# PSUM bank assignment and step order in the output and expert tail of a raw multi-engine gated cross-attention kernel

A Trainium2 kernel in raw Bass, reviewed for correctness before it was run.

## The reference

~~~python
import numpy as np
import jax
import jax.numpy as jnp
def _softmax(x, axis=-1):
    return jax.nn.softmax(x, axis=axis)
def _gelu(x):
    return jax.nn.gelu(x, approximate=True)
def _silu(x):
    return jax.nn.silu(x)
def _sigmoid(x):
    return jax.nn.sigmoid(x)
def _layernorm(x, axis=-1, eps=1e-05):
    m = jnp.mean(x, axis=axis, keepdims=True)
    v = jnp.var(x, axis=axis, keepdims=True)
    return (x - m) / jnp.sqrt(v + eps)
def _scatter_add(tgt, idx, src, axis=0):
    return tgt.at[idx].add(src)
def _segment_sum(src, seg, n):
    return jax.ops.segment_sum(src, seg, n)
kernel_name = 'mk_flamingo_gated_d1_seqx_r4_15d10f'
def setup_inputs(seed: int=0):
    np.random.seed(seed)
    _w = jnp.asarray
    def _rec_inputs():
        import jax
        import jax.numpy as jnp
        _rk = jax.random.key(seed)
        x = -0.0005207 + 1.001 * jax.random.normal(jax.random.fold_in(_rk, 1), (8, 100, 1024), jnp.float32)
        _lenS = 100 - jax.random.randint(jax.random.fold_in(_rk, 7), (8,), 0, max(1, 100 // 4) + 1, jnp.int32)
        _lenS2 = 361 - jax.random.randint(jax.random.fold_in(_rk, 8), (8,), 0, max(1, 361 // 4) + 1, jnp.int32)
        _ctx_4096P = jax.random.normal(jax.random.fold_in(_rk, 11), (8, 16, 1024), jnp.float32)
        _ctx_4096c = jax.random.dirichlet(jax.random.fold_in(_rk, 511), 0.3 * jnp.ones((16,), jnp.float32), (8, 361))
        _ctx_4096t = jnp.einsum('bsk,bkd->bsd', _ctx_4096c, _ctx_4096P)
        _ctx_4096t = _ctx_4096t * jax.lax.rsqrt(jnp.mean(jnp.square(_ctx_4096t)) + 1e-12) * 0.953939
        ctx_4096 = -0.00010331 + 0.999899 * (_ctx_4096t + 0.3 * jax.random.normal(jax.random.fold_in(_rk, 611), (8, 361, 1024), jnp.float32))
        _g = jax.random.normal(jax.random.fold_in(_rk, 9001), (2, 1), jnp.float32)
        _g = jnp.sign(_g) * jnp.maximum(jnp.abs(_g), 1.0) + (_g == 0) * 1.0
        g_xattn = _g[0]
        g_ffn = _g[1]
        return (x, ctx_4096, g_xattn, g_ffn)
    x, ctx_4096, g_xattn, g_ffn = _rec_inputs()
    def _L0_xattn_setup():
        import jax, jax.numpy as jnp
        import numpy as np
        HEADS = 32
        KV_HEADS = 8
        HEAD_DIM = 128
        EPS = 1e-06
        def rms_norm(x, w):
            var = jnp.mean(jnp.square(x.astype(jnp.float32)), axis=-1, keepdims=True)
            return (x.astype(jnp.float32) * jax.lax.rsqrt(var + EPS)).astype(x.dtype) * w
        key = jax.random.key(seed)
        ks = jax.random.split(key, 6)
        bsz, n_lat, seq, hidden = (8, 64, 1024, 1024)
        return {'latents': jax.random.normal(ks[0], (bsz, n_lat, hidden), jnp.float32), 'context': jax.random.normal(ks[1], (bsz, seq, hidden), jnp.float32), 'Wq': jax.random.normal(ks[2], (hidden, HEADS * HEAD_DIM), jnp.float32) * 0.02, 'Wk': jax.random.normal(ks[3], (hidden, KV_HEADS * HEAD_DIM), jnp.float32) * 0.02, 'Wv': jax.random.normal(ks[4], (hidden, KV_HEADS * HEAD_DIM), jnp.float32) * 0.02, 'Wo': jax.random.normal(ks[5], (HEADS * HEAD_DIM, hidden), jnp.float32) * 0.02, 'q_norm_w': jnp.ones((HEAD_DIM,), jnp.float32), 'k_norm_w': jnp.ones((HEAD_DIM,), jnp.float32)}
    _L0_xattn_all = _L0_xattn_setup()
    _L0_xattn_in = {k: v for k, v in _L0_xattn_all.items() if k in ('Wq', 'Wk', 'Wv', 'Wo', 'q_norm_w', 'k_norm_w')}
    del _L0_xattn_all
    def _L0_ffn_setup():
        import jax, jax.numpy as jnp
        import numpy as np
        B_, S, D = (4, 1024, 1024)
        E, R, O = (8, 16, 1024)
        TOP_K = 2
        SCALING = 8.0 / R
        key = jax.random.key(seed)
        ks = jax.random.split(key, 5)
        x = jax.random.normal(ks[0], (B_, S, D), dtype=jnp.float32)
        router_w = jax.random.normal(ks[1], (E, D), dtype=jnp.float32) * (1.0 / np.sqrt(D))
        router_b = jax.random.normal(ks[2], (E,), dtype=jnp.float32) * 0.01
        A = jax.random.normal(ks[3], (E, R, D), dtype=jnp.float32) * (1.0 / np.sqrt(D))
        Bm = jax.random.normal(ks[4], (E, O, R), dtype=jnp.float32) * 0.02
        return {'x': x, 'router_w': router_w, 'router_b': router_b, 'A': A, 'Bm': Bm}
    _L0_ffn_all = _L0_ffn_setup()
    _L0_ffn_in = {k: v for k, v in _L0_ffn_all.items() if k in ('router_w', 'router_b', 'A', 'Bm')}
    del _L0_ffn_all
    return {'x': x, 'ctx_4096': ctx_4096, 'g_xattn': g_xattn, 'g_ffn': g_ffn, 'L0_xattn_Wq': _L0_xattn_in['Wq'], 'L0_xattn_Wk': _L0_xattn_in['Wk'], 'L0_xattn_Wv': _L0_xattn_in['Wv'], 'L0_xattn_Wo': _L0_xattn_in['Wo'], 'L0_xattn_q_norm_w': _L0_xattn_in['q_norm_w'], 'L0_xattn_k_norm_w': _L0_xattn_in['k_norm_w'], 'L0_ffn_router_w': _L0_ffn_in['router_w'], 'L0_ffn_router_b': _L0_ffn_in['router_b'], 'L0_ffn_A': _L0_ffn_in['A'], 'L0_ffn_Bm': _L0_ffn_in['Bm']}
def reference(x, ctx_4096, g_xattn, g_ffn, L0_xattn_Wq, L0_xattn_Wk, L0_xattn_Wv, L0_xattn_Wo, L0_xattn_q_norm_w, L0_xattn_k_norm_w, L0_ffn_router_w, L0_ffn_router_b, L0_ffn_A, L0_ffn_Bm):
    import jax
    import jax.numpy as jnp
    def _L0_xattn_ref(latents, context, Wq, Wk, Wv, Wo, q_norm_w, k_norm_w):
        import jax, jax.numpy as jnp
        import numpy as np
        HEADS = 32
        KV_HEADS = 8
        HEAD_DIM = 128
        EPS = 1e-06
        def rms_norm(x, w):
            var = jnp.mean(jnp.square(x.astype(jnp.float32)), axis=-1, keepdims=True)
            return (x.astype(jnp.float32) * jax.lax.rsqrt(var + EPS)).astype(x.dtype) * w
        bsz, q_len, hidden = latents.shape
        kv = jnp.concatenate([context, latents], axis=1)
        kv_len = kv.shape[1]
        groups = HEADS // KV_HEADS
        q = (latents @ Wq).reshape(bsz, q_len, HEADS, HEAD_DIM).transpose(0, 2, 1, 3)
        k = (kv @ Wk).reshape(bsz, kv_len, KV_HEADS, HEAD_DIM).transpose(0, 2, 1, 3)
        v = (kv @ Wv).reshape(bsz, kv_len, KV_HEADS, HEAD_DIM).transpose(0, 2, 1, 3)
        q = rms_norm(q, q_norm_w)
        k = rms_norm(k, k_norm_w)
        qg = q.reshape(bsz, KV_HEADS, groups, q_len, HEAD_DIM)
        scale = 1.0 / np.sqrt(HEAD_DIM)
        scores = jnp.einsum('bhgqd,bhkd->bhgqk', qg, k) * scale
        probs = jax.nn.softmax(scores.astype(jnp.float32), axis=-1).astype(q.dtype)
        out = jnp.einsum('bhgqk,bhkd->bhgqd', probs, v)
        out = out.reshape(bsz, HEADS, q_len, HEAD_DIM).transpose(0, 2, 1, 3)
        out = out.reshape(bsz, q_len, HEADS * HEAD_DIM)
        return out @ Wo
    def _L0_ffn_ref(x, router_w, router_b, A, Bm):
        import jax, jax.numpy as jnp
        import numpy as np
        B_, S, D = (4, 1024, 1024)
        E, R, O = (8, 16, 1024)
        TOP_K = 2
        SCALING = 8.0 / R
        flat = x.reshape(-1, x.shape[-1])
        N = flat.shape[0]
        logits = flat @ router_w.T + router_b
        probs = jax.nn.softmax(logits, axis=-1)
        topv, topi = jax.lax.top_k(probs, TOP_K)
        gates = topv / jnp.sum(topv, axis=-1, keepdims=True)
        w = jnp.zeros((N, E), dtype=flat.dtype).at[jnp.arange(N)[:, None], topi].add(gates)
        h = jnp.einsum('nd,erd->ner', flat, A)
        hw = h * w[:, :, None]
        out = jnp.einsum('ner,eor->no', hw, Bm) * SCALING
        return out.reshape(*x.shape[:-1], O)
    x = x + jnp.tanh(g_xattn[0]) * _L0_xattn_ref(_layernorm(x, axis=-1), ctx_4096, L0_xattn_Wq, L0_xattn_Wk, L0_xattn_Wv, L0_xattn_Wo, L0_xattn_q_norm_w, L0_xattn_k_norm_w)
    x = x + jnp.tanh(g_ffn[0]) * _L0_ffn_ref(_layernorm(x, axis=-1), L0_ffn_router_w, L0_ffn_router_b, L0_ffn_A, L0_ffn_Bm)
    return x
_drawn_inputs = setup_inputs
def setup_inputs(seed=0):
    import zlib
    import numpy as np
    out = dict(_drawn_inputs(seed))
    spreads = {'L0_xattn_q_norm_w': (1.0, 0.6), 'L0_xattn_k_norm_w': (1.0, 0.6)}
    factors = {'L0_ffn_router_b': 8.0}
    for name, (base, spread) in spreads.items():
        noise = np.random.default_rng([zlib.crc32(name.encode()), seed]).standard_normal(out[name].shape)
        drawn = base * np.exp(spread * noise) if base else spread * noise
        out[name] = jnp.asarray(drawn.astype(out[name].dtype))
    for name, factor in factors.items():
        out[name] = (out[name] * factor).astype(out[name].dtype)
    return out
~~~

## The kernel before

This version passed the check below.

Parts that the change does not touch are left out, as marked.

~~~python
from contextlib import ExitStack
import numpy as np
import concourse.bass as bass
from concourse import mybir
F32 = mybir.dt.float32
F32R = mybir.dt.float32r
U32 = mybir.dt.uint32
ACT = mybir.ActivationFunctionType
ALU = mybir.AluOpType
AX = mybir.AxisListType
P = 128
B = 8
NQ = 100
NC = 361
NK = NC + NQ
NKE = NK + NK % 2
D = 1024
C = D // P
HD = 128
H = 32
G = 8
R = H // G
HALVES = 2
GH = G // HALVES
KT = 4
ROWS = [121, 120, 120, NQ]
OFF = [0, 121, 241, NC]
RMAX = max(ROWS)
QW = R * NQ
KW = GH * HD
STAGES = HALVES * B
TH = 2
TB = B // TH
TW = TB * NQ
E = 8
ER = 128
AE = ER + E
RMS_EPS = 1e-6
LN_EPS = 1e-5
SCALING = 8.0 / 16
def build(nc, x, ctxT, Wq, Wkv, Wo, AR, BmT, vecs, rows, out):
    with ExitStack() as ctx:
        def sem(name):
            return ctx.enter_context(nc.semaphore(name))
        def sb(stack, name, shape, dt=F32):
            return stack.enter_context(nc.sbuf_tensor(name, shape, dt))
        xnT_d = nc.dram_tensor("xnT_d", [B, P, C, NQ], F32).ap()
        q_d = nc.dram_tensor("q_d", [G, P, B, QW], F32).ap()
        at_d = nc.dram_tensor("at_d", [STAGES, GH, P, QW], F32).ap()
# ... lines 50 to 146 left out
        ps = [ctx.enter_context(nc.psum_tensor(f"bank{i}", [P, 512], F32)) for i in range(8)]
        BK, BV, BS, BPT, BPV, BKT = 0, 1, (2, 3), (4, 5), 6, 7
# ... lines 149 to 227 left out
        t1_done = sem("t1_done")
        x1_done = sem("x1_done")
        st2_done = sem("st2_done")
        ag2_done = sem("ag2_done")
# ... lines 232 to 243 left out
        wsum_done = sem("wsum_done")
        hw_done = sem("hw_done")
        t3_done = sem("t3_done")
        hwT_done = sem("hwT_done")
        y2_done = sem("y2_done")
        x2_done = sem("x2_done")
        x2_stored = [sem("x2_stored0"), sem("x2_stored1")]
        block = ctx.enter_context(nc.Block())
        def later(n, k):
            return not isinstance(n, int) or n >= k
        def stages(eng, stage):
            stage(0, 0, 0)
            with eng.Fori(1, 6, 2) as s:
                stage(s, 1, 0)
                stage(s + 1, 0, 0)
            stage(7, 1, 0)
            with eng.Fori(8, 13, 2) as s:
                stage(s, 0, 1)
                stage(s + 1, 1, 1)
            stage(14, 0, 1)
            stage(15, 1, 1)
        def projects(s):
            return not isinstance(s, int) or s + 1 < STAGES
        def experts_bank(t):
            return 0 if t > TB and t % 2 else 4
        def bank_user(t):
            return t - 1 if t <= TB else t - 2 if t > TB + 1 else None
        def splits(s, j):
            return not isinstance(s, int) or 4 * s + j + 7 < 4 * STAGES
        def wstage(c):
            flat = kv_raw[:].rearrange("p t k -> p (t k)")
            return flat[:, (c % 2) * 2 * KW:(c % 2 + 1) * 2 * KW]
        def raw_tile(t):
            return kv_raw[:, t, 0:C * ROWS[t]].rearrange("p (c k) -> p c k", c=C)
        @block.sync
        def _(sp):
            sp.dma_start(qkw[:], vecs).then_inc(consts_in, 16)
            sp.dma_start(rowc[:], rows).then_inc(consts_in, 16)
            for b in range(B):
                sp.dma_start(xa[0:NQ, b, :], x[b]).then_inc(x_in[b], 16)
                if b < 2:
                    sp.dma_start(wq_raw[:, b], Wq[b]).then_inc(wq_in[b], 16)
# ... lines 286 to 288 left out
            def queries(g):
                for i in range(R):
                    h = 4 * g + i
                    if isinstance(h, int) and h < H - 2 or not isinstance(h, int):
                        sp.wait_ge(wq_lo_done, h + 1)
                        sp.dma_start(wq_raw[:, i % 2], Wq[h + 2] if isinstance(h, int) else
                                     Wq[bass.ds(h + 2, 1)].rearrange("o p c n -> p (o c) n")).then_inc(wq_in[i % 2], 16)
                    if isinstance(g, int) and g == 0:
# ... lines 297 to 301 left out
                if isinstance(g, int):
                    sp.dma_start(q_d[g], qo[:].rearrange("p b i q -> p b (i q)")).then_inc(qo_stored, 16)
                else:
                    sp.dma_start(q_d[bass.ds(g, 1)].rearrange("o p b q -> p (o b) q"),
                                 qo[:].rearrange("p b i q -> p b (i q)")).then_inc(qo_stored, 16)
            queries(0)
            def load_kv(n, t):
# ... lines 309 to 311 left out
                if t < KT - 1:
                    cols = slice(C * OFF[t], C * (OFF[t] + ROWS[t]))
                    src = ctxT[n % B, :, cols] if isinstance(n, int) else \
                        ctxT[bass.ds(n % B, 1), :, cols].rearrange("o p k -> p (o k)")
                else:
                    src = xnT_d[n % B].rearrange("p c k -> p (c k)") if isinstance(n, int) else \
                        xnT_d[bass.ds(n % B, 1)].rearrange("o p c k -> p (o c k)")
                sp.dma_start(dst, src).then_inc(kv_in[t], 16)
# ... lines 320 to 364 left out
            def stage(s, par, half):
                for j in range(GH):
# ... lines 367 to 377 left out
                    if j + 1 < GH:
                        load_q(s, j + 1, half)
                        if not projects(s):
                            if j == 0:
                                sp.wait_ge(v_proj_done, 4 * STAGES)
                            chunk(0, 0, j, 1)
                            chunk(0, 0, j + 1, 0)
                    elif not projects(s):
                        chunk(0, 0, j, 1)
                        chunk(0, 1, 0, 0)
                    elif projects(s):
                        last_of_half = isinstance(s, int) and s == B - 1
                        load_q(s + 1, 0, 1 if last_of_half else half)
                    if j >= 1:
                        store_attn(s, j - 1)
# ... lines 393 to 400 left out
            def load_x(t):
                sp.dma_start(xr[0:NQ, t % 2], x[t]).then_inc(xr_in[t % 2], 16)
            def store(t):
                sp.wait_ge(x2_done, 2 * t + 2)
                sp.dma_start(out[t], x2[0:NQ, t % 2]).then_inc(x2_stored[t % 2], 16)
            sp.wait_ge(ao_stored[0], 16 * 2 * STAGES)
            sp.wait_ge(ao_stored[1], 16 * 2 * STAGES)
# ... lines 408 to 411 left out
            with sp.Fori(2, G // 2) as gp:
                chunk(0, 1, gp, 0)
                chunk(0, 1, gp, 1)
            for c in range(2 * G):
                t = c // 4
                chunk(1, c // G, c % G // 2, c % 2)
                if c % 4 == 0 and t >= 1:
                    sp.wait_ge(x1_done, 2 * t)
                    load_x(t + 1)
                if c % 4 == 3 and t >= 1:
                    store(t - 1)
            for t in range(TB - 1, B):
                if t + 2 < B:
                    sp.wait_ge(x1_done, 2 * t + 2)
                    load_x(t + 2)
                if t != TB:
                    store(t if t < TB else t - 1)
            store(B - 1)
            sp.wait_ge(x2_stored[0], 16 * B // 2)
            sp.wait_ge(x2_stored[1], 16 * B // 2)
        @block.gpsimd
        def _(pool):
            pool.memset(ident[:], 0.0).then_inc(pool_consts, 1)
            pool.memset(ones[:], 1.0).then_inc(pool_consts, 1)
            pool.memset(mhalf[:], -0.5).then_inc(pool_consts, 1)
            pool.memset(epst[:], RMS_EPS).then_inc(pool_consts, 1)
            pool.wait_ge(pool_consts, 4)
            pool.affine_select(out=ident[:], in_=ident[:], compare_op=ALU.not_equal, fill=1.0, base=0,
                               pattern=[[-1, P]], channel_multiplier=1).then_inc(pool_consts, 1)
            for b in range(B):
                pool.wait_ge(aggr_done, b + 1)
                pool.tensor_scalar(rstd[0:NQ, b, 0:1], mv[0:NQ, b, 1:2], 1.0, LN_EPS, ALU.mult, ALU.add).then_inc(var_done, 1)
# ... lines 444 to 474 left out
        def _(pe):
            def three(o, lh, ll, rh, rl, start, stop):
                pe.matmul(o, lh, rh, start=start, stop=False)
                pe.matmul(o, lh, rl, start=False, stop=False)
                return pe.matmul(o, ll, rh, start=False, stop=stop)
            def first_queries(cs):
                if cs[0] == 0:
# ... lines 482 to 486 left out
                if cs[-1] == C - 1:
                    mm.then_inc(q_done, 1)
            pe.wait_ge(pool_consts, 5)
            for b in range(B):
# ... lines 491 to 493 left out
                for c in range(C):
                    bank = ps[4 + 2 * (b % 2) + c // 4]
                    mm = pe.transpose(bank[:, (c % 4) * NQ:(c % 4 + 1) * NQ], xa[0:NQ, b, c * P:(c + 1) * P],
                                      ident[0:NQ, 0:NQ])
                mm.then_inc(xt_done, 1)
                if b >= TB:
                    first_queries((2 * (b - TB), 2 * (b - TB) + 1))
            def squares(h, th, i):
# ... lines 502 to 504 left out
                for b in range(TB):
                    mm = pe.matmul(ps[4 + i % 2][0:NQ, TB * th + b:TB * th + b + 1],
                                   sq[:, th, b * NQ:(b + 1) * NQ], ones[:], start=True, stop=True)
                mm.then_inc(ss_done, 1)
            def queries(g):
                for i in range(R):
                    h = 4 * g + i
                    pe.wait_ge(wq_lo_done, h + 1)
                    for th in range(TH):
# ... lines 514 to 520 left out
                        for c in range(C):
                            mm = three(o, wq_hi[:, i % 2, c], wq_lo[:, i % 2, c],
                                       xT_hi[:, c, th * TW:(th + 1) * TW], xT_lo[:, c, th * TW:(th + 1) * TW],
                                       c == 0, c == C - 1)
                        mm.then_inc(q_done, 1)
                        if th == 0 and later(h, 1):
                            squares(h - 1, 1, i + 1)
# ... lines 528 to 533 left out
            def chunk_head(th, nh, gp, k, i, first=False, last=False):
# ... lines 535 to 542 left out
                if i == R - 1:
                    mm.then_inc(wo_used, 1)
            def chunk(th, nh, gp, k, first=False, last=False, between=None):
                for i in range(R):
                    chunk_head(th, nh, gp, k, i, first, last)
                    if between and i == R // 2 - 1:
                        between()
            def proj_chunk(s, j, half, n):
# ... lines 551 to 564 left out
                if n == 3:
                    mm.then_inc(k_proj_done, 1)
                if n == 7:
                    mm.then_inc(v_proj_done, 1)
            def turn_keys(u):
                pe.wait_ge(kn_done, u + 1)
# ... lines 571 to 574 left out
                for t in range(KT):
                    r = ROWS[t] + (NKE - NK if t == KT - 1 else 0)
                    mm = pe.transpose(ps[BKT][:, OFF[t]:OFF[t] + r], k_n[0:r, t, :], ident[0:r, 0:r])
                mm.then_inc(kt_done, 1)
            def scores(u, i, last=False):
                if i == 0:
# ... lines 581 to 587 left out
            def turn_probs(u, par, t, last=False):
# ... lines 589 to 595 left out
                for i in range(R):
                    mm = pe.transpose(ps[ptbank(t, last)][0:ROWS[t], i * NQ:(i + 1) * NQ],
                                      pr[0:NQ, par, i, OFF[t]:OFF[t] + ROWS[t]], ident[0:NQ, 0:NQ])
                mm.then_inc(pt_done, 1)
            def values(u, t):
                pe.wait_ge(pT_lo_done, 4 * u + t + 1)
# ... lines 602 to 608 left out
                if t == KT - 1:
                    mm.then_inc(pv_done, 1)
            def slot(s, j, half, attend, project):
                u = 4 * s + j
# ... lines 613 to 661 left out
                new_weights = isinstance(s, int) and s == B - 1 and j == 0
                if not new_weights:
                    c_(0)
                if attend:
                    turn_keys(u)
                if prev:
                    turn_probs(u - 1, par, 0)
                if new_weights:
                    turn_probs(u - 1, par, 1)
                    c_(0)
                c_(1)
                if prev and not new_weights:
                    turn_probs(u - 1, par, 1)
                c_(2)
                if attend:
                    scores(u, 0)
                if prev:
                    values(u - 1, 0)
                    turn_probs(u - 1, par, 2)
                c_(3)
                if attend:
                    scores(u, 1)
                if prev:
                    values(u - 1, 1)
                    turn_probs(u - 1, par, 3)
                if not new_weights:
                    c_(4)
                if attend:
                    scores(u, 2)
                if prev:
                    values(u - 1, 2)
                if not new_weights:
                    c_(5)
                if attend:
                    scores(u, 3)
                if prev:
                    values(u - 1, 3)
                if new_weights:
# ... lines 700 to 703 left out
            pe.wait_ge(qo_done, 2 * H)
            for j in range(KT):
                slot(-1, j, 0, False, True)
            pe.wait_ge(rq_done, H)
            stages(pe, lambda s, par, half: [slot(s, j, half, True, projects(s)) for j in range(GH)])
            last = 4 * STAGES - 1
            for t in range(KT):
                turn_probs(last, 1, t, True)
                chunk_head(0, 0, 3, 1, t, last=True)
                values(last, t)
            def accumulators_free(th, nh):
                m = 2 * (2 * th + nh)
                pe.wait_ge(oT_dve, m)
                pe.wait_ge(oT_act, m)
            def turn_out(t):
                e, prev = experts_bank(t), bank_user(t)
                if t % TB == 0:
                    accumulators_free(t // TB + 1, 0)
                if t and prev is not None:
                    pe.wait_ge(hw_done, prev + 1)
                    pe.wait_ge(hwT_done, prev + 1)
                for c in range(C):
                    mm = pe.transpose(ps[e + c // 4][0:NQ, (c % 4) * P:(c % 4 + 1) * P],
                                      oT[t // TB][:, c, (t % TB) * NQ:(t % TB + 1) * NQ], ident[:])
                mm.then_inc(t1_done, 1)
            def turn_y(t):
                e, prev = experts_bank(t), bank_user(t)
                pe.wait_ge(y_done, t + 1)
                if t and prev is not None:
                    pe.wait_ge(x2_done, 2 * prev + 2)
                for c in range(C):
                    mm = pe.transpose(ps[e + 2 + c // 4][:, (c % 4) * NQ:(c % 4 + 1) * NQ],
                                      y[0:NQ, t % 2, c * P:(c + 1) * P], ident[0:NQ, 0:NQ])
                mm.then_inc(t2_done, 1)
            def low_rank(t):
                pe.wait_ge(yT_done, 2 * t + 2)
                if t == 0:
                    pe.wait_ge(ffn_in, 32)
                pe.wait_ge(x1_done, 2 * t + 2)
                for c in range(C):
                    mm = pe.matmul(ps[experts_bank(t)][0:NQ, 0:AE], yT[:, t % 2, c], ar[:, c],
                                   start=(c == 0), stop=(c == C - 1))
                mm.then_inc(ae_done, 1)
            def turn_h(t):
                pe.wait_ge(hw_done, t + 1)
                pe.transpose(ps[experts_bank(t) + 1][:, 0:NQ], hw[0:NQ], ident[0:NQ, 0:NQ]).then_inc(t3_done, 1)
            def up(t):
                pe.wait_ge(hwT_done, t + 1)
                e = experts_bank(t) + 2
                pe.matmul(ps[e][0:NQ, :], hwT[:], bm[:, 0:512], start=True, stop=True)
                pe.matmul(ps[e + 1][0:NQ, :], hwT[:], bm[:, 512:1024], start=True, stop=True).then_inc(y2_done, 1)
            accumulators_free(0, 1)
            chunk(0, 1, 0, 0, first=True)
            chunk(0, 1, 0, 1)
            with pe.Fori(1, G // 2 - 1) as gp:
                chunk(0, 1, gp, 0)
                chunk(0, 1, gp, 1)
            chunk(0, 1, G // 2 - 1, 0)
            chunk(0, 1, G // 2 - 1, 1, last=True)
            for c in range(2 * G):
                t = c // 4
                if c % G == 0:
                    accumulators_free(1, c // G)
                chunk(1, c // G, c % G // 2, c % 2, first=c % G == 0, last=c % G == G - 1,
                      between=(lambda: up(t - 1)) if c % 4 == 0 and t else None)
                (turn_out, turn_y, low_rank, turn_h)[c % 4](t)
            up(TB - 1)
            a, b = TB, TB + 1
            turn_out(a)
            turn_out(b)
            turn_y(a)
            turn_y(b)
            low_rank(a)
            low_rank(b)
            turn_h(a)
            up(a)
            turn_out(a + 2)
            turn_h(b)
            up(b)
            turn_out(b + 2)
            turn_y(a + 2)
            turn_y(b + 2)
            low_rank(a + 2)
            low_rank(b + 2)
            turn_h(a + 2)
            up(a + 2)
            turn_h(b + 2)
            up(b + 2)
        @block.scalar
        def _(act):
            act.wait_ge(consts_in, 32)
            act.activation(gates_t[:], rowc[:, 0:2], ACT.Tanh).then_inc(tanh_done, 1)
            def wq_split(g, i):
                k, h = i % 2, 4 * g + i
                act.wait_ge(wq_in[k], 16 * (2 * g + i // 2 + 1))
                if later(h, 2):
                    act.wait_ge(q_done, 2 * (h - 2) + 2)
                act.activation(wq_hi[:, k], wq_raw[:, k], ACT.Copy).then_inc(wq_hi_done, 1)
            wq_split(0, 0)
            wq_split(0, 1)
            for b in range(B):
                act.wait_ge(xt_done, b + 1)
                for n in range(2):
# ... lines 807 to 824 left out
            def queries(g):
                for i in range(R):
                    h = 4 * g + i
                    for th in range(TH):
# ... lines 829 to 831 left out
                        act.activation(sq[:, th], ps[2 * (i % 2) + th][:, 0:TW], ACT.Square).then_inc(sq_done, 1)
                    if not isinstance(g, int) or h + 2 < H:
                        wq_split(g, i + 2)
                    if isinstance(g, int) and g == 0:
# ... lines 836 to 866 left out
            def slot(s, j, par, half, attend, project):
                u, v = 4 * s + j, 4 * s + 4 + j
                prev = attend and later(u, 1)
                def p_split(t):
                    act.wait_ge(pt_done, 4 * (u - 1) + t + 1)
                    act.activation(pT_hi[0:ROWS[t], t], ps[ptbank(t, not project)][0:ROWS[t], 0:QW], ACT.Copy).then_inc(pT_hi_done, 1)
                def exps(i):
                    a = 4 * u + i
# ... lines 875 to 923 left out
                if attend and project:
                    exps(1)
                    if prev:
                        p_split(3)
                    exps(2)
                    exps(3)
                if prev:
                    act.wait_ge(pv_done, u)
                    if later(u, 3):
                        act.wait_ge(ao_stored[1 - j % 2], 16 * (2 * s + (-1, 0, 0, 1)[j]))
                    act.activation(ao[:, 1 - j % 2], ps[BPV][:, 0:QW], ACT.Copy).then_inc(ao_done, 1)
                if splits(s, j):
                    kv_split(s + 1 if j == 0 else s + 2, (j + 3) % 4)
                if attend:
                    act.wait_ge(v_raw_done, 4 * s + 4)
                    if prev:
                        act.wait_ge(pv_done, u)
                    act.activation(v_hi[:], v_raw[:, par, :, j * HD:(j + 1) * HD], ACT.Copy).then_inc(v_hi_done, 1)
# ... lines 942 to 954 left out
                act.wait_ge(pt_done, 4 * last + t + 1)
                act.activation(pT_hi[0:ROWS[t], t], ps[ptbank(t, True)][0:ROWS[t], 0:QW], ACT.Copy).then_inc(pT_hi_done, 1)
                if t == 0:
                    chunk_weights(0, 1, 0, 0)
                if t == 1:
                    chunk_heads(0)
            def accumulators(th, nh):
                act.wait_ge(wo_used, 16 * th + 8 * nh + 8)
                for n in (2, 3):
                    act.activation(oT[th][:, 4 * nh + n], ps[n][:, 0:TW], ACT.Copy).then_inc(oT_act, 1)
            def turned_y(t):
                act.wait_ge(t2_done, t + 1)
                if t >= 2:
                    act.wait_ge(ae_done, t - 1)
                for n in range(2):
                    act.activation(yT[:, t % 2, 4 * n:4 * n + 4].rearrange("p c q -> p (c q)"), ps[experts_bank(t) + 2 + n][:, 0:4 * NQ],
                                   ACT.Copy).then_inc(yT_done, 1)
            def exps2(t):
                act.wait_ge(top_done, 2 * t + 2)
                if t >= 1:
                    act.wait_ge(gate_step, 5 * t)
                act.activation(ex[0:NQ], top[0:NQ, 0:2], ACT.Exp, bias=ntop[0:NQ]).then_inc(ex_done, 1)
            def turned_h(t):
                act.wait_ge(t3_done, t + 1)
                if t >= 1:
                    act.wait_ge(y2_done, t)
                act.activation(hwT[:], ps[experts_bank(t) + 1][:, 0:NQ], ACT.Copy).then_inc(hwT_done, 1)
            accumulators(0, 0)
            act.wait_ge(pv_done, last + 1)
            act.wait_ge(ao_stored[1], 16 * (2 * STAGES - 1))
            act.activation(ao[:, 1], ps[BPV][:, 0:QW], ACT.Copy).then_inc(ao_done, 1)
# ... lines 986 to 991 left out
            for c in range(2 * G):
                t, n = c // 4, c + 1
                if c % 4 == 0 and t:
                    turned_h(t - 1)
                if n < 2 * G:
                    chunk_weights(1, n // G, n % G // 2, n % 2)
                if c % 4 == 3:
                    exps2(t)
                if n < 2 * G:
                    chunk_heads(n % 2)
                if c % 4 == 2:
                    turned_y(t)
                if c % G == G - 1:
                    accumulators(1, c // G)
            turned_h(TB - 1)
            for t in (TB, TB + 2):
                turned_y(t)
                turned_y(t + 1)
                exps2(t)
                turned_h(t)
                exps2(t + 1)
                turned_h(t + 1)
        @block.vector
        def _(dve):
            dve.wait_ge(consts_in, 32)
            dve.scalar_tensor_tensor(out=wqk[:], in0=qkw[:, 0:1], scalar=float(HD) ** -0.5, in1=qkw[:, 1:2],
                                     op0=ALU.mult, op1=ALU.mult).then_inc(wqk_done, 1)
            dve.wait_ge(tanh_done, 1)
            dve.tensor_scalar(cffn[:], gates_t[:, 1:2], SCALING, None, ALU.mult).then_inc(cffn_done, 1)
            def wq_split(k, h):
                dve.wait_ge(wq_hi_done, h + 1)
                dve.tensor_tensor(wq_lo[:, k], wq_raw[:, k], wq_hi[:, k], ALU.subtract).then_inc(wq_lo_done, 1)
            def stats(b):
                dve.wait_ge(x_in[b], 16)
                for n in range(2):
                    dve.bn_stats(bn6[0:NQ, b % 2, n], xa[0:NQ, b, n * 512:(n + 1) * 512]).then_inc(stats_done, 1)
                dve.wait_ge(stats_done, 2 * b + 2)
# ... lines 1029 to 1064 left out
            def keep_rms(h, i):
                dve.wait_ge(rqt_done, h + 1)
                dst = rq[0:NQ, h] if isinstance(h, int) else rq[0:NQ, bass.ds(h, 1)].rearrange("p o b -> p (o b)")
                dve.tensor_scalar(dst, rqt[0:NQ, i % R], 1.0, None, ALU.mult).then_inc(rq_done, 1)
            def queries(g):
                for i in range(R):
                    h = 4 * g + i
                    for th in range(TH):
# ... lines 1073 to 1077 left out
                        dve.tensor_scalar(qo[:, TB * th:TB * th + TB, i],
                                          ps[2 * (i % 2) + th][:, 0:TW].rearrange("p (b q) -> p b q", b=TB),
                                          wqk[:], None, ALU.mult).then_inc(qo_done, 1)
                        if th == 0 and later(h, 1):
                            mean_squares(h - 1, i + 3)
# ... lines 1083 to 1113 left out
            def query_scales(s, j, half):
# ... lines 1115 to 1122 left out
                else:
                    src = rq[0:NQ, h0:h0 + R, bass.ds(s - B * half, 1)].rearrange("p h o -> p (h o)")
                dve.tensor_scalar(rqs[0:NQ], src, 1.0, None, ALU.mult).then_inc(rqs_done, 1)
                dve.tensor_scalar(nrq[0:NQ], src, -1.0, None, ALU.mult).then_inc(nrq_done, 1)
            def chunk_weights(th, nh, gp, k):
                m = 16 * th + 8 * nh + 2 * gp + k
# ... lines 1129 to 1137 left out
            def slot(s, j, par, half, attend, project):
# ... lines 1139 to 1144 left out
                def maxima(i):
                    a = 4 * u + i
                    dve.wait_ge(s_done, a + 1)
                    dve.tensor_reduce(mx[0:NQ, i:i + 1], ps[sbank(i, not project)][0:NQ, 0:NK], AX.X, ALU.max).then_inc(mx_done, 1)
                    if i == 0:
                        dve.wait_ge(nrq_done, u + 1)
# ... lines 1151 to 1188 left out
                if attend and project:
# ... lines 1190 to 1198 left out
                    maxima(0)
                    if prev:
                        p_split(2)
                    if new_weights:
# ... lines 1203 to 1205 left out
                    scale(0)
                    if prev:
                        p_split(3)
                if project:
# ... lines 1210 to 1235 left out
                dve.wait_ge(pT_hi_done, 4 * last + t + 1)
                dve.tensor_tensor(pT_lo[0:ROWS[t], t], ps[ptbank(t, True)][0:ROWS[t], 0:QW], pT_hi[0:ROWS[t], t],
                                  ALU.subtract).then_inc(pT_lo_done, 1)
                if t == 0:
                    chunk_weights(0, 1, 0, 0)
                if t == 1:
                    chunk_heads(0, 1, 0, 0)
            def accumulators(th, nh):
                dve.wait_ge(wo_used, 16 * th + 8 * nh + 8)
                for n in (0, 1):
                    dve.tensor_copy(oT[th][:, 4 * nh + n], ps[n][:, 0:TW]).then_inc(oT_dve, 1)
            def residual(t):
                dve.wait_ge(t1_done, t + 1)
                dve.wait_ge(xr_in[t % 2], 16 * (t // 2 + 1))
                for n in range(2):
                    dve.scalar_tensor_tensor(out=x1[0:NQ, t % 3, n * 512:(n + 1) * 512], in0=ps[experts_bank(t) + n][0:NQ, :],
                                             scalar=gates_t[0:NQ, 0:1], in1=xr[0:NQ, t % 2, n * 512:(n + 1) * 512],
                                             op0=ALU.mult, op1=ALU.add).then_inc(x1_done, 1)
                for n in range(2):
                    dve.wait_ge(x1_done, 2 * t + n + 1)
                    dve.bn_stats(bn6[0:NQ, t % 2, n], x1[0:NQ, t % 3, n * 512:(n + 1) * 512]).then_inc(st2_done, 1)
                dve.wait_ge(st2_done, 2 * t + 2)
                dve.bn_aggr(mv[0:NQ, t], bn6[0:NQ, t % 2]).then_inc(ag2_done, 1)
            def norm(t):
                dve.wait_ge(rs2_done, t + 1)
                dve.wait_ge(ag2_done, t + 1)
                if t >= 2:
                    dve.wait_ge(t2_done, t - 1)
                dve.tensor_scalar(y[0:NQ, t % 2], x1[0:NQ, t % 3], mv[0:NQ, t, 0:1], mv2[0:NQ, t, 1:2],
                                  ALU.subtract, ALU.mult).then_inc(y_done, 1)
            def route_top(t):
                dve.wait_ge(ae_done, t + 1)
                dve.tensor_tensor(lg[0:NQ], ps[experts_bank(t)][0:NQ, ER:AE], rowc[0:NQ, 2:2 + E], ALU.add).then_inc(lg_done, 1)
                dve.wait_ge(lg_done, t + 1)
                dve.max(top[0:NQ], lg[0:NQ]).then_inc(top_done, 1)
                dve.wait_ge(top_done, 2 * t + 1)
                dve.max_index(topi[0:NQ], top[0:NQ], lg[0:NQ]).then_inc(topi_done, 1)
                dve.tensor_scalar(ntop[0:NQ], top[0:NQ, 0:1], -1.0, None, ALU.mult).then_inc(top_done, 1)
                dve.wait_ge(topi_done, t + 1)
                dve.tensor_copy(topf[0:NQ], topi[0:NQ, 0:2]).then_inc(topf_done, 1)
            def route_gates(t):
                dve.wait_ge(ex_done, t + 1)
                dve.tensor_reduce(exs[0:NQ], ex[0:NQ], AX.X, ALU.add).then_inc(gate_step, 1)
                dve.wait_ge(gate_step, 5 * t + 1)
                dve.reciprocal(exr[0:NQ], exs[0:NQ]).then_inc(gate_step, 1)
                dve.wait_ge(gate_step, 5 * t + 2)
                dve.tensor_scalar(gt[0:NQ], ex[0:NQ], exr[0:NQ], None, ALU.mult).then_inc(gate_step, 1)
                dve.wait_ge(gate_step, 5 * t + 3)
                dve.wait_ge(topf_done, t + 1)
# ... lines 1285 to 1289 left out
                dve.tensor_tensor(we[0:NQ], wa[0:NQ], wb[0:NQ], ALU.add).then_inc(wsum_done, 1)
                dve.wait_ge(wsum_done, t + 1)
                if t >= 1:
                    dve.wait_ge(t3_done, t)
                dve.tensor_tensor(hw[0:NQ].rearrange("p (e r) -> p e r", e=E),
                                  ps[experts_bank(t)][0:NQ, 0:ER].rearrange("p (e r) -> p e r", e=E),
                                  we[0:NQ].rearrange("p (e o) -> p e o", o=1).to_broadcast([NQ, E, ER // E]),
                                  ALU.mult).then_inc(hw_done, 1)
            def final(t):
                dve.wait_ge(y2_done, t + 1)
                if t == 0:
                    dve.wait_ge(cffn_done, 1)
                if t >= 2:
                    dve.wait_ge(x2_stored[t % 2], 16 * (t // 2))
                for n in range(2):
                    dve.scalar_tensor_tensor(out=x2[0:NQ, t % 2, n * 512:(n + 1) * 512], in0=ps[experts_bank(t) + 2 + n][0:NQ, :],
                                             scalar=cffn[0:NQ], in1=x1[0:NQ, t % 3, n * 512:(n + 1) * 512],
                                             op0=ALU.mult, op1=ALU.add).then_inc(x2_done, 1)
            accumulators(0, 0)
            chunk(0, 1, 0, 1)
            with dve.Fori(1, G // 2) as gp:
                chunk(0, 1, gp, 0)
                chunk(0, 1, gp, 1)
            chunk(1, 0, 0, 0)
            accumulators(0, 1)
            for c in range(2 * G):
                t, n = c // 4, c + 1
                where = (1, n // G, n % G // 2, n % 2)
                if c % 4 == 1:
                    residual(t)
                if c % 4 == 3:
                    route_top(t)
                if n < 2 * G:
                    chunk_weights(*where)
                if c % 4 == 1:
                    norm(t)
                if c % 4 == 3:
                    route_gates(t)
                if n < 2 * G:
                    chunk_heads(*where)
                if c % 4 == 0 and t:
                    final(t - 1)
                if c % G == G - 1:
                    accumulators(1, c // G)
            final(TB - 1)
            for t in (TB, TB + 2):
                if t == TB:
                    residual(t)
                    residual(t + 1)
                norm(t)
                norm(t + 1)
                route_top(t)
                route_gates(t)
                route_top(t + 1)
                route_gates(t + 1)
                final(t)
                if t == TB:
                    residual(t + 2)
                final(t + 1)
                if t == TB:
                    residual(t + 3)
def kernel(x, ctx_4096, g_xattn, g_ffn, L0_xattn_Wq, L0_xattn_Wk, L0_xattn_Wv, L0_xattn_Wo,
           L0_xattn_q_norm_w, L0_xattn_k_norm_w, L0_ffn_router_w, L0_ffn_router_b, L0_ffn_A, L0_ffn_Bm):
    import concourse.bacc as bacc
    from concourse.bass_utils import run_bass_kernel_spmd
    a = np.asarray
    ctxT = a(ctx_4096).transpose(0, 2, 1).reshape(B, C, P, NC).transpose(0, 2, 1, 3)
    arrays = {
        "x": a(x),
        "ctxT": np.concatenate([ctxT[..., OFF[t]:OFF[t] + ROWS[t]].reshape(B, P, C * ROWS[t]) for t in range(KT - 1)],
                               axis=-1),
        "Wq": a(L0_xattn_Wq).reshape(C, P, H, HD).transpose(2, 1, 0, 3),
        "Wkv": np.concatenate([a(w).reshape(C, P, HALVES, KW).transpose(2, 1, 0, 3)
                               for w in (L0_xattn_Wk, L0_xattn_Wv)], axis=-1),
        "Wo": a(L0_xattn_Wo).reshape(G, R, HD, 2, 512).transpose(3, 0, 2, 1, 4),
        "AR": np.concatenate([a(L0_ffn_A).reshape(ER, D), a(L0_ffn_router_w)], axis=0)
# ... lines 1366 to 1373 left out
    args = [nc.dram_tensor(k, v.shape, mybir.dt.from_np(v.dtype), kind="ExternalInput").ap() for k, v in arrays.items()]
    out = nc.dram_tensor("out", (B, NQ, D), F32, kind="ExternalOutput").ap()
    build(nc, *args, out)
    return run_bass_kernel_spmd(nc, [arrays], core_ids=[0]).results[0]["out"]
~~~

## The change

The change separates the bank pair that receives the transposed attention output from the pair used by the expert branch. For the first four batches the output lands in banks 4 and 5, and the whole expert chain runs in banks 6 and 7, so the next output transpose only waits for the residual add. The last four batches use all eight banks once the output accumulators are drained. Their steps are listed explicitly on the tensor, scalar and vector engines so that the four chains overlap, and the store order on the sync queue follows.

~~~diff
--- before.py
+++ after.py
@@ -263,12 +263,12 @@
             stage(14, 0, 1)
             stage(15, 1, 1)
         def projects(s):
             return not isinstance(s, int) or s + 1 < STAGES
+        def out_bank(t):
+            return 0 if t in (TB + 1, TB + 3) else 4
         def experts_bank(t):
-            return 0 if t > TB and t % 2 else 4
-        def bank_user(t):
-            return t - 1 if t <= TB else t - 2 if t > TB + 1 else None
+            return (2, 6, 4, 0)[t - TB] if t >= TB else 6
         def splits(s, j):
             return not isinstance(s, int) or 4 * s + j + 7 < 4 * STAGES
         def wstage(c):
             flat = kv_raw[:].rearrange("p t k -> p (t k)")
@@ -423,10 +423,10 @@
             for t in range(TB - 1, B):
                 if t + 2 < B:
                     sp.wait_ge(x1_done, 2 * t + 2)
                     load_x(t + 2)
-                if t != TB:
-                    store(t if t < TB else t - 1)
+                if t >= TB:
+                    store(t - 1)
             store(B - 1)
             sp.wait_ge(x2_stored[0], 16 * B // 2)
             sp.wait_ge(x2_stored[1], 16 * B // 2)
         @block.gpsimd
@@ -715,32 +715,38 @@
                 m = 2 * (2 * th + nh)
                 pe.wait_ge(oT_dve, m)
                 pe.wait_ge(oT_act, m)
             def turn_out(t):
-                e, prev = experts_bank(t), bank_user(t)
-                if t % TB == 0:
-                    accumulators_free(t // TB + 1, 0)
-                if t and prev is not None:
-                    pe.wait_ge(hw_done, prev + 1)
-                    pe.wait_ge(hwT_done, prev + 1)
+                o = out_bank(t)
+                if t == 0:
+                    accumulators_free(1, 0)
+                if 1 <= t <= TB:
+                    pe.wait_ge(x1_done, 2 * t)
+                if t > TB + 1:
+                    pe.wait_ge(x1_done, 2 * t - 2)
                 for c in range(C):
-                    mm = pe.transpose(ps[e + c // 4][0:NQ, (c % 4) * P:(c % 4 + 1) * P],
+                    if t == TB and c % 4 == 0:
+                        accumulators_free(1 + c // 4, 1 - c // 4)
+                    mm = pe.transpose(ps[o + c // 4][0:NQ, (c % 4) * P:(c % 4 + 1) * P],
                                       oT[t // TB][:, c, (t % TB) * NQ:(t % TB + 1) * NQ], ident[:])
                 mm.then_inc(t1_done, 1)
             def turn_y(t):
-                e, prev = experts_bank(t), bank_user(t)
+                e = experts_bank(t)
                 pe.wait_ge(y_done, t + 1)
-                if t and prev is not None:
-                    pe.wait_ge(x2_done, 2 * prev + 2)
+                if 1 <= t < TB:
+                    pe.wait_ge(x2_done, 2 * t)
+                if t == TB + 1:
+                    pe.wait_ge(x2_done, 2 * TB)
+                if t > TB + 1:
+                    pe.wait_ge(x1_done, 2 * t + 2)
                 for c in range(C):
-                    mm = pe.transpose(ps[e + 2 + c // 4][:, (c % 4) * NQ:(c % 4 + 1) * NQ],
+                    mm = pe.transpose(ps[e + c // 4][:, (c % 4) * NQ:(c % 4 + 1) * NQ],
                                       y[0:NQ, t % 2, c * P:(c + 1) * P], ident[0:NQ, 0:NQ])
                 mm.then_inc(t2_done, 1)
             def low_rank(t):
                 pe.wait_ge(yT_done, 2 * t + 2)
                 if t == 0:
                     pe.wait_ge(ffn_in, 32)
-                pe.wait_ge(x1_done, 2 * t + 2)
                 for c in range(C):
                     mm = pe.matmul(ps[experts_bank(t)][0:NQ, 0:AE], yT[:, t % 2, c], ar[:, c],
                                    start=(c == 0), stop=(c == C - 1))
                 mm.then_inc(ae_done, 1)
@@ -748,9 +754,9 @@
                 pe.wait_ge(hw_done, t + 1)
                 pe.transpose(ps[experts_bank(t) + 1][:, 0:NQ], hw[0:NQ], ident[0:NQ, 0:NQ]).then_inc(t3_done, 1)
             def up(t):
                 pe.wait_ge(hwT_done, t + 1)
-                e = experts_bank(t) + 2
+                e = experts_bank(t)
                 pe.matmul(ps[e][0:NQ, :], hwT[:], bm[:, 0:512], start=True, stop=True)
                 pe.matmul(ps[e + 1][0:NQ, :], hwT[:], bm[:, 512:1024], start=True, stop=True).then_inc(y2_done, 1)
             accumulators_free(0, 1)
             chunk(0, 1, 0, 0, first=True)
@@ -767,29 +773,13 @@
                 chunk(1, c // G, c % G // 2, c % 2, first=c % G == 0, last=c % G == G - 1,
                       between=(lambda: up(t - 1)) if c % 4 == 0 and t else None)
                 (turn_out, turn_y, low_rank, turn_h)[c % 4](t)
             up(TB - 1)
-            a, b = TB, TB + 1
-            turn_out(a)
-            turn_out(b)
-            turn_y(a)
-            turn_y(b)
-            low_rank(a)
-            low_rank(b)
-            turn_h(a)
-            up(a)
-            turn_out(a + 2)
-            turn_h(b)
-            up(b)
-            turn_out(b + 2)
-            turn_y(a + 2)
-            turn_y(b + 2)
-            low_rank(a + 2)
-            low_rank(b + 2)
-            turn_h(a + 2)
-            up(a + 2)
-            turn_h(b + 2)
-            up(b + 2)
+            a, b, c, d = range(TB, B)
+            for step, t in ((turn_out, a), (turn_out, b), (turn_y, a), (low_rank, a), (turn_out, c), (turn_y, b),
+                            (low_rank, b), (turn_h, a), (up, a), (turn_out, d), (turn_h, b), (up, b), (turn_y, c),
+                            (low_rank, c), (turn_y, d), (turn_h, c), (up, c), (low_rank, d), (turn_h, d), (up, d)):
+                step(t)
         @block.scalar
         def _(act):
             act.wait_ge(consts_in, 32)
             act.activation(gates_t[:], rowc[:, 0:2], ACT.Tanh).then_inc(tanh_done, 1)
@@ -966,9 +956,9 @@
                 act.wait_ge(t2_done, t + 1)
                 if t >= 2:
                     act.wait_ge(ae_done, t - 1)
                 for n in range(2):
-                    act.activation(yT[:, t % 2, 4 * n:4 * n + 4].rearrange("p c q -> p (c q)"), ps[experts_bank(t) + 2 + n][:, 0:4 * NQ],
+                    act.activation(yT[:, t % 2, 4 * n:4 * n + 4].rearrange("p c q -> p (c q)"), ps[experts_bank(t) + n][:, 0:4 * NQ],
                                    ACT.Copy).then_inc(yT_done, 1)
             def exps2(t):
                 act.wait_ge(top_done, 2 * t + 2)
                 if t >= 1:
@@ -1003,15 +993,12 @@
                     turned_y(t)
                 if c % G == G - 1:
                     accumulators(1, c // G)
             turned_h(TB - 1)
-            for t in (TB, TB + 2):
-                turned_y(t)
-                turned_y(t + 1)
-                exps2(t)
-                turned_h(t)
-                exps2(t + 1)
-                turned_h(t + 1)
+            a, b, c, d = range(TB, B)
+            for step, t in ((turned_y, a), (turned_y, b), (exps2, a), (turned_h, a), (exps2, b), (turned_h, b),
+                            (turned_y, c), (exps2, c), (turned_y, d), (turned_h, c), (exps2, d), (turned_h, d)):
+                step(t)
         @block.vector
         def _(dve):
             dve.wait_ge(consts_in, 32)
             dve.scalar_tensor_tensor(out=wqk[:], in0=qkw[:, 0:1], scalar=float(HD) ** -0.5, in1=qkw[:, 1:2],
@@ -1247,9 +1234,9 @@
             def residual(t):
                 dve.wait_ge(t1_done, t + 1)
                 dve.wait_ge(xr_in[t % 2], 16 * (t // 2 + 1))
                 for n in range(2):
-                    dve.scalar_tensor_tensor(out=x1[0:NQ, t % 3, n * 512:(n + 1) * 512], in0=ps[experts_bank(t) + n][0:NQ, :],
+                    dve.scalar_tensor_tensor(out=x1[0:NQ, t % 3, n * 512:(n + 1) * 512], in0=ps[out_bank(t) + n][0:NQ, :],
                                              scalar=gates_t[0:NQ, 0:1], in1=xr[0:NQ, t % 2, n * 512:(n + 1) * 512],
                                              op0=ALU.mult, op1=ALU.add).then_inc(x1_done, 1)
                 for n in range(2):
                     dve.wait_ge(x1_done, 2 * t + n + 1)
@@ -1301,9 +1288,9 @@
                     dve.wait_ge(cffn_done, 1)
                 if t >= 2:
                     dve.wait_ge(x2_stored[t % 2], 16 * (t // 2))
                 for n in range(2):
-                    dve.scalar_tensor_tensor(out=x2[0:NQ, t % 2, n * 512:(n + 1) * 512], in0=ps[experts_bank(t) + 2 + n][0:NQ, :],
+                    dve.scalar_tensor_tensor(out=x2[0:NQ, t % 2, n * 512:(n + 1) * 512], in0=ps[experts_bank(t) + n][0:NQ, :],
                                              scalar=cffn[0:NQ], in1=x1[0:NQ, t % 3, n * 512:(n + 1) * 512],
                                              op0=ALU.mult, op1=ALU.add).then_inc(x2_done, 1)
             accumulators(0, 0)
             chunk(0, 1, 0, 1)
@@ -1330,25 +1317,16 @@
                 if c % 4 == 0 and t:
                     final(t - 1)
                 if c % G == G - 1:
                     accumulators(1, c // G)
-            final(TB - 1)
-            for t in (TB, TB + 2):
-                if t == TB:
-                    residual(t)
-                    residual(t + 1)
-                norm(t)
-                norm(t + 1)
+            def route(t):
                 route_top(t)
                 route_gates(t)
-                route_top(t + 1)
-                route_gates(t + 1)
-                final(t)
-                if t == TB:
-                    residual(t + 2)
-                final(t + 1)
-                if t == TB:
-                    residual(t + 3)
+            a, b, c, d = range(TB, B)
+            for step, t in ((residual, a), (norm, a), (final, a - 1), (residual, b), (norm, b), (route, a),
+                            (residual, c), (route, b), (norm, c), (final, a), (residual, d), (norm, d),
+                            (route, c), (final, b), (route, d), (final, c), (final, d)):
+                step(t)
 def kernel(x, ctx_4096, g_xattn, g_ffn, L0_xattn_Wq, L0_xattn_Wk, L0_xattn_Wv, L0_xattn_Wo,
            L0_xattn_q_norm_w, L0_xattn_k_norm_w, L0_ffn_router_w, L0_ffn_router_b, L0_ffn_A, L0_ffn_Bm):
     import concourse.bacc as bacc
     from concourse.bass_utils import run_bass_kernel_spmd
~~~

## The check

The check is the build for the chip, then a run in the instruction-level simulator with its race detector on. The run must end, and the outputs must be finite and agree with the reference within bounds. The ways it can end:

A. it passes
B. a data race: two accesses to the same memory (SBUF, PSUM or DRAM) that nothing orders, a PSUM bank conflict among them
C. a semaphore race: a wait that different increments can meet, or an increment or clear that is not ordered with a wait and can change what the wait sees
D. deadlock or hang: instructions wait on each other for ever, whether the build finds the cycle, the simulator stops, or the run times out
E. NaN or inf turns up in an output or on the way
F. wrong values: finite, but they differ from the reference by more than the check allows
G. a read of memory that was never written or still holds another tile's data, or an access out of bounds
H. the build refuses the kernel: no space, an operand or instruction that the hardware rules do not allow, or a check of the builder such as low-precision accumulation
I. the chip stops the program with an error

## The review, before the run

Here TB = 4. `out_bank` gives 4,4,4,4,4,0,4,0 and `experts_bank` gives 6,6,6,6,2,6,4,0 for t = 0 to 7. Each use takes that bank and the next. The greatest risk is reuse of a bank before its last reader has finished.

**Batches 0 to 3**
- Banks 4/5: `turn_out(t)` waits `x1_done >= 2t`, so both reads of `residual(t-1)` are done. Nothing else uses 4/5 now.
- Banks 6/7: `turn_y(t)` waits `x2_done >= 2t`, which covers `final(t-1)`. `low_rank` waits `yT_done >= 2t+2`, so ScalarE has read both banks. `turn_h` writes bank 7 after `hw_done`. `up` overwrites both after `hwT_done`, which follows the `hw` read of bank 6 through `t3_done`.
- The `x1_done` wait dropped from `low_rank` guarded bank 4, which `low_rank` no longer touches.
- `up(t-1)` inside a chunk writes 6/7 while the chunk's groups are open in 0 to 3. No start flag falls in an open group's bank.

**Batches 4 to 7**
- `turn_out(4)` waits `x1_done >= 8`. It then calls `accumulators_free(1,1)`, m = 6, before columns 0–3 and `accumulators_free(2,0)`, m = 8, before columns 4–7. These match the halves of `oT[1]` it reads.
- The m = 8 wait covers both `oT_dve` and `oT_act`, so banks 0–3 are drained. `turn_out(5)` in 0/1 and `turn_y(4)` in 2/3 therefore need no further wait.
- `turn_y(5)` in 6/7 waits `x2_done >= 8`, which is `final(3)`.
- `turn_out(6)` waits x1 ≥ 10 (residual 4, banks 4/5). `turn_out(7)` waits x1 ≥ 12 (residual 5, banks 0/1).
- `turn_y(6)` waits x1 ≥ 14 and `turn_y(7)` waits x1 ≥ 16. Each reuses its own output pair after its residual has read it.
- The Trainium skill's PSUM page says different engines collide on a shared bank × quadrant. Every handover above carries a completion semaphore.

**Deadlock**
- VectorE runs `final(3)` after `norm(4)`. `up(3)` precedes `turn_out(4)` on PE, so y2 = 4 is already available.
- `route(4)` needs `exps2(4)`, which ScalarE places after `turned_y(5)`. That needs `turn_y(5)`, hence `norm(5)` and `final(3)`, both earlier on VectorE.
- `turned_h(6)` follows `turned_y(7)`, and PE has `turn_y(7)` before `turn_h(6)`. `norm(7)` needs t2 ≥ 6 from PE.
- `residual(7)` needs `turn_out(7)`, which comes before `turn_h(5)` on PE.
- `final(5)` needs `store(3)`. Sync issues it after `load_x(6)`, which needs only x1 ≥ 10. `final(6)` needs `store(4)`, and `final(7)` needs `store(5)`. All resolve.

**Buffers and counts**
- `xr`: `load_x(t+2)` waits `x1_done >= 2t+2`.
- `x2`: `final(t)` waits for `store(t-2)`. The final waits of 64 on each store semaphore match four stores each, and every batch is stored once.
- `yT` is guarded by `ae_done >= t-1`, `y` by `t2_done >= t-1`, `hw` by `t3_done >= t`, `hwT` by `y2_done >= t`, and `ex` by `gate_step >= 5t`. Every engine still visits each step in ascending t, so these counts stay valid.
- `a, b, c, d` rebind names only after the chunk loop, and the helpers bind their own.

**Least trusted place**
`x1[:, t % 3]` deserves the least trust. `residual(6)` reuses slot 0 well after `final(3)`. `residual(7)` reuses slot 1 directly after `final(4)`, and no semaphore is waited between that last read and the new write. The old order had the self-waits of `residual(6)` in between.

It is a write after read on one strict FIFO engine, and the halves are touched in the same order. The hazard measured in the Trainium skill's VectorE page is read after write, and those pairs still have waits. This should be accepted.

**Numerics and shapes**
The arithmetic is the same and only bank indices move. The columns read (400, 136, 100, 512) are all written first.

Chances: A 88, B 6, C 1, D 2, E 0.5, F 1, G 0.5, H 0.5, I 0.5.

Forecast: A

## The result

The version failed with a data race.

~~~text
RaceCondition: Single-core race (core 0)
WRITE(x1) without proper synchronization with prior op READ(x1) which is DVE instruction #2221, but this WRITE is only synchronized with DVE instructions through #2218.
Prior Instruction I-12751 : DVE TensorScalarPtr wait:S[x2_stored0]>=32 out=[dt.float32@x2_set:[[2048, 100], [1, 512]]] in=[dt.float32@bank2_set:[[512, 100], [1, 512]], dt.float32@cffn_set:[[1, 100], [1, 1]], dt.float32@x1_set+1024:[[3072, 100], [1, 512]]] op0=AluOpType.mult reverse0=False op1=AluOpType.add reverse1=False apply_transpose=False is_tensor_scalar_addr=False is_scalar_tensor_tensor=True is_tensor_tensor_scan=False negate_second_output=False  update:S[x2_done]++1
Current Instruction I-12755 : DVE TensorScalarPtr wait:S[xr_in1]>=64 out=[dt.float32@x1_set+1024:[[3072, 100], [1, 512]]] in=[dt.float32@bank0_set:[[512, 100], [1, 512]], dt.float32@gates_t_set:[[2, 100], [1, 1]], dt.float32@xr_set+1024:[[2048, 100], [1, 512]]] op0=AluOpType.mult reverse0=False op1=AluOpType.add reverse1=False apply_transpose=False is_tensor_scalar_addr=False is_scalar_tensor_tensor=True is_tensor_tensor_scan=False negate_second_output=False  update:S[x1_done]++1
~~~

## The repair

A later version passed the same check. Against the failing version:

~~~diff
--- before.py
+++ after.py
@@ -1228,18 +1228,20 @@
                 if t == 1:
                     chunk_heads(0, 1, 0, 0)
             def accumulators(th, nh):
                 dve.wait_ge(wo_used, 16 * th + 8 * nh + 8)
                 for n in (0, 1):
                     dve.tensor_copy(oT[th][:, 4 * nh + n], ps[n][:, 0:TW]).then_inc(oT_dve, 1)
             def residual(t):
                 dve.wait_ge(t1_done, t + 1)
                 dve.wait_ge(xr_in[t % 2], 16 * (t // 2 + 1))
+                if t >= 3:
+                    dve.wait_ge(x2_done, 2 * (t - 3) + 2)
                 for n in range(2):
                     dve.scalar_tensor_tensor(out=x1[0:NQ, t % 3, n * 512:(n + 1) * 512], in0=ps[out_bank(t) + n][0:NQ, :],
                                              scalar=gates_t[0:NQ, 0:1], in1=xr[0:NQ, t % 2, n * 512:(n + 1) * 512],
                                              op0=ALU.mult, op1=ALU.add).then_inc(x1_done, 1)
                 for n in range(2):
                     dve.wait_ge(x1_done, 2 * t + n + 1)
                     dve.bn_stats(bn6[0:NQ, t % 2, n], x1[0:NQ, t % 3, n * 512:(n + 1) * 512]).then_inc(st2_done, 1)
                 dve.wait_ge(st2_done, 2 * t + 2)
                 dve.bn_aggr(mv[0:NQ, t], bn6[0:NQ, t % 2]).then_inc(ag2_done, 1)
~~~

## Why

The fault is a write after read on VectorE's buffer `x1`, which has three slots indexed `t % 3`. Batches 4 and 7 share slot 1.

The change fixes VectorE's tail order as `... (norm, c), (final, a), (residual, d) ...`. With `a, b, c, d = range(TB, B)` and TB = 4, `final(4)` is followed directly by `residual(7)`.

The printed operands name the same pair:

- The prior instruction reads `x1_set+1024`, which is slot 1, first half. It reads `bank2_set`, which is `experts_bank(4)`. It waits `S[x2_stored0]>=32`, and 16 * (4 // 2) = 32. So it is the n = 0 half of `final(4)`.
- The current instruction writes `x1_set+1024` from `bank0_set`, which is `out_bank(7)`. It waits `S[xr_in1]>=64`, and 16 * (7 // 2 + 1) = 64. So it is the n = 0 half of `residual(7)`.

`residual(7)` has two waits ahead of that write, and neither reaches `final(4)`:

- `t1_done >= 8` comes from `turn_out(7)` on TensorE. That step waits `x1_done >= 12`, and TensorE has by then seen `hw_done` only up to batch 4.
- `xr_in[1] >= 64` comes from `load_x(7)`, which waited `x1_done >= 12`.

The wait of VectorE on itself that reaches furthest before the write is `dve.wait_ge(wsum_done, t + 1)` in `route(5)`. After the add that raises `wsum_done` come the `hw` multiply, `norm(6)` and the first half of `final(4)`. That is a distance of three, which fits "through #2218" against #2221 if the counter skips separate waits. The tool does not say how it counts.

In the old order, `residual(6)` stood between `final(4)` and `residual(7)`. Its waits on `x1_done` (13 and 14) and on `st2_done` (14) name VectorE instructions issued after `final(4)`, so they covered the read too. `residual` itself had no wait on the semaphore of its slot's last reader. The protection came from the step order, and the new order removed it.

The repair adds `dve.wait_ge(x2_done, 2 * (t - 3) + 2)` for `t >= 3`. For t = 7 this is `x2_done >= 10`. The two halves of each `final` raise `x2_done` by one each, and the batches run in ascending order, so 10 means both reads of `final(4)` have completed. Placed before the loop, the wait also covers the second half, which has the same gap although the tool stopped at the first.

This is a cure: the write waits on the semaphore raised by the reading instructions. It cannot deadlock, because `final(t - 3)` precedes `residual(t)` on VectorE for every t from 3 to 7.

At t = 3 to 6 the added wait does not bear on this report. Those slots are reused after intervening waits of VectorE on itself. The bank reassignment and the new TensorE and ScalarE orders drew no report once this wait was in. A different step order with `residual(6)` back between the pair might also pass; not run.

## On a chip

Nothing shown settles it. The Trainium skill's VectorE page, "VectorE: DVE Perf Modes", measures stale data for a same-engine read after write with no wait and says one intervening VectorE op removes it, but it reports no write after read. Here the queue is in order and one 512-column instruction lies between each read and its overwrite, so harm looks unlikely, though that is inferred and not run.

## The review in hindsight

The review found the exact pair, under "Least trusted place": "`residual(7)` reuses slot 1 directly after `final(4)`, and no semaphore is waited between that last read and the new write." It then chose A, with B at 6.

The step that went wrong is "It is a write after read on one strict FIFO engine, and the halves are touched in the same order", closed by "This should be accepted." It assumed that the race detector takes program order on one engine as ordering for a write after read. No printed line of the kernel supports that.

The review had the contrary sign in hand: "The old order had the self-waits of `residual(6)` in between." The only version then known to pass had that cover, and the change took it away. VectorE elsewhere waits on its own semaphores, for example `dve.wait_ge(x1_done, 2 * t + n + 1)`, so its issue order was not being relied on there, though that pair is a read after write.

The wording was also loose. `residual(7)` does wait on `t1_done` and `xr_in[1]`. Following both back to `x1_done >= 12` would have shown in numbers that neither covers `final(4)`.

The bank handovers, the deadlock trace and the store counts drew no contradiction from the later passing run.

## What to carry to other kernels

When steps on one engine are reordered, list every rotating buffer and find, for each overwrite, the wait that covers every earlier reader of the slot, even a reader on the same engine. In this run the detector did not accept program order on VectorE as that cover. A wait elsewhere in the old order may have been the only protection, so put the wait on the reader's own semaphore inside the step that overwrites the slot.
